# Feed-forward phase: three gather buffers, an eight-block square buffer for the last two layer-norm statistics, and a new step schedule

A Trainium2 kernel in raw Bass, reviewed for correctness before it was run.

## The reference

~~~python
import numpy as np
import jax
import jax.numpy as jnp
def _softmax(x, axis=-1):
    return jax.nn.softmax(x, axis=axis)
def _gelu(x):
    return jax.nn.gelu(x, approximate=True)
def _silu(x):
    return jax.nn.silu(x)
def _sigmoid(x):
    return jax.nn.sigmoid(x)
def _layernorm(x, axis=-1, eps=1e-05):
    m = jnp.mean(x, axis=axis, keepdims=True)
    v = jnp.var(x, axis=axis, keepdims=True)
    return (x - m) / jnp.sqrt(v + eps)
def _scatter_add(tgt, idx, src, axis=0):
    return tgt.at[idx].add(src)
def _segment_sum(src, seg, n):
    return jax.ops.segment_sum(src, seg, n)
kernel_name = 'mk_audio_tower_d1_tok_audfeat4096_r4_b67b80'
def setup_inputs(seed: int=0):
    np.random.seed(seed)
    _w = jnp.asarray
    def _rec_inputs():
        import jax
        import jax.numpy as jnp
        _rk = jax.random.key(seed)
        x = -0.000392918 + 0.999932 * jax.random.normal(jax.random.fold_in(_rk, 1), (32, 256, 256), jnp.float32)
        return x
    x = _rec_inputs()
    def _L0_tok_setup():
        import jax, jax.numpy as jnp
        import numpy as np
        STRIDE = 4
        HEADS = 8
        KSIZE = 5
        PAD_L = 4
        def _layernorm(x, g, b, eps=1e-05):
            mu = jnp.mean(x, axis=-1, keepdims=True)
            var = jnp.mean((x - mu) ** 2, axis=-1, keepdims=True)
            return (x - mu) * jax.lax.rsqrt(var + eps) * g + b
        key = jax.random.key(seed)
        ks = jax.random.split(key, 6)
        B, T, C = (8, 512, 256)
        D = 1024
        x = jax.random.normal(ks[0], (B, T, C), dtype=jnp.float32)
        W_proj = jax.random.normal(ks[1], (C * STRIDE, D), dtype=jnp.float32) * 0.02
        b_proj = jnp.zeros((D,), dtype=jnp.float32)
        ln_g = jnp.ones((D,), dtype=jnp.float32)
        ln_b = jnp.zeros((D,), dtype=jnp.float32)
        W_wgen = jax.random.normal(ks[2], (D, HEADS * KSIZE), dtype=jnp.float32) * 0.02
        b_wgen = jnp.zeros((HEADS * KSIZE,), dtype=jnp.float32)
        W_ff = jax.random.normal(ks[3], (D, D), dtype=jnp.float32) * 0.02
        b_ff = jnp.zeros((D,), dtype=jnp.float32)
        return {'x': x, 'W_proj': W_proj, 'b_proj': b_proj, 'ln_g': ln_g, 'ln_b': ln_b, 'W_wgen': W_wgen, 'b_wgen': b_wgen, 'W_ff': W_ff, 'b_ff': b_ff}
    _L0_tok_all = _L0_tok_setup()
    _L0_tok_in = {k: v for k, v in _L0_tok_all.items() if k in ('W_proj', 'b_proj', 'ln_g', 'ln_b', 'W_wgen', 'b_wgen', 'W_ff', 'b_ff')}
    del _L0_tok_all
    def _L0_attn_setup():
        import jax, jax.numpy as jnp
        import numpy as np
        B, S, HIDDEN = (2, 512, 1024)
        TP = 2
        PART = HIDDEN // TP
        NUM_HEADS = 16 // TP
        HEAD_DIM = PART // NUM_HEADS
        MASKED_BIAS = -10000.0
        key = jax.random.key(seed)
        k_x, k_wq, k_bq, k_wo, k_bo = jax.random.split(key, 5)
        x = jax.random.normal(k_x, (B, S, HIDDEN), dtype=jnp.float32)
        w_qkv = jax.random.normal(k_wq, (3 * PART, HIDDEN), dtype=jnp.float32) * 0.02
        b_qkv = jax.random.normal(k_bq, (3 * PART,), dtype=jnp.float32) * 0.02
        w_o = jax.random.normal(k_wo, (HIDDEN, PART), dtype=jnp.float32) * 0.02
        b_o = jax.random.normal(k_bo, (HIDDEN,), dtype=jnp.float32) * 0.02
        return {'x': x, 'w_qkv': w_qkv, 'b_qkv': b_qkv, 'w_o': w_o, 'b_o': b_o}
    _L0_attn_all = _L0_attn_setup()
    _L0_attn_in = {k: v for k, v in _L0_attn_all.items() if k in ('w_qkv', 'b_qkv', 'w_o', 'b_o')}
    del _L0_attn_all
    def _L0_ffn_setup():
        import jax, jax.numpy as jnp
        import numpy as np
        B, L, H, Dh, M = (4, 512, 16, 64, 256)
        D = H * Dh
        key = jax.random.key(seed)
        kx, ku, kd, kp = jax.random.split(key, 4)
        x = jax.random.normal(kx, (B, L, D), dtype=jnp.float32)
        up = jax.random.normal(ku, (H, Dh, M), dtype=jnp.float32)
        down = jax.random.normal(kd, (H, M, Dh), dtype=jnp.float32)
        perm = jax.random.permutation(kp, D)
        return {'x': x, 'up': up, 'down': down, 'perm': perm}
    _L0_ffn_all = _L0_ffn_setup()
    _L0_ffn_in = {k: v for k, v in _L0_ffn_all.items() if k in ('up', 'down', 'perm')}
    del _L0_ffn_all
    return {'x': x, 'L0_tok_W_proj': _L0_tok_in['W_proj'], 'L0_tok_b_proj': _L0_tok_in['b_proj'], 'L0_tok_ln_g': _L0_tok_in['ln_g'], 'L0_tok_ln_b': _L0_tok_in['ln_b'], 'L0_tok_W_wgen': _L0_tok_in['W_wgen'], 'L0_tok_b_wgen': _L0_tok_in['b_wgen'], 'L0_tok_W_ff': _L0_tok_in['W_ff'], 'L0_tok_b_ff': _L0_tok_in['b_ff'], 'L0_attn_w_qkv': _L0_attn_in['w_qkv'], 'L0_attn_b_qkv': _L0_attn_in['b_qkv'], 'L0_attn_w_o': _L0_attn_in['w_o'], 'L0_attn_b_o': _L0_attn_in['b_o'], 'L0_ffn_up': _L0_ffn_in['up'], 'L0_ffn_down': _L0_ffn_in['down'], 'L0_ffn_perm': _L0_ffn_in['perm']}
def reference(x, L0_tok_W_proj, L0_tok_b_proj, L0_tok_ln_g, L0_tok_ln_b, L0_tok_W_wgen, L0_tok_b_wgen, L0_tok_W_ff, L0_tok_b_ff, L0_attn_w_qkv, L0_attn_b_qkv, L0_attn_w_o, L0_attn_b_o, L0_ffn_up, L0_ffn_down, L0_ffn_perm):
    import jax
    import jax.numpy as jnp
    def _L0_tok_ref(x, W_proj, b_proj, ln_g, ln_b, W_wgen, b_wgen, W_ff, b_ff):
        import jax, jax.numpy as jnp
        import numpy as np
        STRIDE = 4
        HEADS = 8
        KSIZE = 5
        PAD_L = 4
        def _layernorm(x, g, b, eps=1e-05):
            mu = jnp.mean(x, axis=-1, keepdims=True)
            var = jnp.mean((x - mu) ** 2, axis=-1, keepdims=True)
            return (x - mu) * jax.lax.rsqrt(var + eps) * g + b
        B, T, C = x.shape
        folded_T = T // STRIDE
        xf = x[:, :folded_T * STRIDE].reshape(B, folded_T, C * STRIDE)
        h = xf @ W_proj + b_proj
        D = h.shape[-1]
        R = D // HEADS
        res = h
        y = _layernorm(h, ln_g, ln_b)
        w = (y @ W_wgen + b_wgen).reshape(B, folded_T, HEADS, KSIZE)
        w = jax.nn.softmax(w, axis=-1)
        yp = jnp.pad(y, ((0, 0), (PAD_L, 0), (0, 0)))
        taps = jnp.stack([yp[:, k:k + folded_T] for k in range(KSIZE)], axis=0)
        taps = taps.reshape(KSIZE, B, folded_T, HEADS, R)
        conv = jnp.einsum('kbthr,bthk->bthr', taps, w).reshape(B, folded_T, D)
        out = res + jax.nn.relu(conv @ W_ff + b_ff)
        return out
    def _L0_attn_ref(x, w_qkv, b_qkv, w_o, b_o):
        import jax, jax.numpy as jnp
        import numpy as np
        B, S, HIDDEN = (2, 512, 1024)
        TP = 2
        PART = HIDDEN // TP
        NUM_HEADS = 16 // TP
        HEAD_DIM = PART // NUM_HEADS
        MASKED_BIAS = -10000.0
        b, s, _ = x.shape
        qkv = x @ w_qkv.T + b_qkv
        q, k, v = jnp.split(qkv, 3, axis=-1)
        def to_heads(a):
            return a.reshape(b, s, NUM_HEADS, HEAD_DIM).transpose(0, 2, 1, 3)
        q, k, v = (to_heads(q), to_heads(k), to_heads(v))
        scores = jnp.einsum('bhfc,bhtc->bhft', k, q)
        causal = jnp.triu(jnp.ones((s, s), dtype=bool))
        scores = jnp.where(causal[None, None], scores, MASKED_BIAS)
        attn = jax.nn.softmax(scores, axis=-2)
        vals = jnp.einsum('bhft,bhfc->bhtc', attn, v)
        vals = vals.transpose(0, 2, 1, 3).reshape(b, s, PART)
        out = vals @ w_o.T + b_o
        return out
    def _L0_ffn_ref(x, up, down, perm):
        import jax, jax.numpy as jnp
        import numpy as np
        B, L, H, Dh, M = (4, 512, 16, 64, 256)
        D = H * Dh
        b, l, Dm = x.shape
        h, d = (up.shape[0], up.shape[1])
        unperm = jnp.argsort(perm)
        t = x.reshape(b * l, Dm)
        t = t[:, perm]
        t = t.reshape(b * l, h, d)
        t = jnp.einsum('bhd,hdm->bhm', t, up)
        t = jax.nn.gelu(t, approximate=False)
        t = jnp.einsum('bhm,hmd->bhd', t, down)
        t = t.reshape(b * l, h * d)
        t = t[:, unperm]
        out = t.reshape(b, l, Dm)
        return out
    h = _L0_tok_ref(x, L0_tok_W_proj, L0_tok_b_proj, L0_tok_ln_g, L0_tok_ln_b, L0_tok_W_wgen, L0_tok_b_wgen, L0_tok_W_ff, L0_tok_b_ff)
    h = h + _L0_attn_ref(_layernorm(h, axis=-1), L0_attn_w_qkv, L0_attn_b_qkv, L0_attn_w_o, L0_attn_b_o)
    h = h + _L0_ffn_ref(_layernorm(h, axis=-1), L0_ffn_up, L0_ffn_down, L0_ffn_perm)
    return h
_drawn_inputs = setup_inputs
def setup_inputs(seed=0):
    import zlib
    import numpy as np
    out = dict(_drawn_inputs(seed))
    spreads = {'L0_tok_b_proj': (0.0, 0.1),
     'L0_tok_ln_g': (1.0, 0.2),
     'L0_tok_ln_b': (0.0, 0.1),
     'L0_tok_b_wgen': (0.0, 0.1),
     'L0_tok_b_ff': (0.0, 0.1)}
    factors = {'L0_attn_b_qkv': 2.821}
    for name, (base, spread) in spreads.items():
        noise = np.random.default_rng([zlib.crc32(name.encode()), seed]).standard_normal(out[name].shape)
        drawn = base * np.exp(spread * noise) if base else spread * noise
        out[name] = jnp.asarray(drawn.astype(out[name].dtype))
    for name, factor in factors.items():
        out[name] = (out[name] * factor).astype(out[name].dtype)
    return out
~~~

## The kernel before

This version passed the check below.

Parts that the change does not touch are left out, as marked.

~~~python
import concourse.bass as bass
from concourse import mybir
from contextlib import ExitStack
BATCH, FRAMES, CHANNELS, STRIDE = 32, 256, 256, 4
SEQ = FRAMES // STRIDE
D = CHANNELS * STRIDE
TOKENS = BATCH * SEQ
P = 128
KB = D // P
N = 512
CH = TOKENS // N
TILES = N // P
TAPS, CONV_HEADS = 5, 8
LOGITS = TAPS * CONV_HEADS
PART = 512
HEAD = 64
PAIRS = PART // P
FF_HEADS, FF_IN, FF_MID = 16, 64, 256
FFB = 2 * FF_MID // P
EPS = 1e-5
MASKED = -10000.0
B_PROJ, LN_G, LN_B, B_FF, B_O, B_Q, B_K, B_V, B_GEN = 0, 8, 16, 24, 32, 40, 44, 48, 52
VECS = 53
UNITS = TILES * CONV_HEADS
ROW = P + TAPS - 1
BAND = SEQ * (ROW + 1) + SEQ
def audio_tower(nc, x_t, w_proj, w_ff, w_gen, w_qkv_t, w_o_t, up, down, vecs, perm, *outs):
    F32, F32R, I32, U8 = mybir.dt.float32, mybir.dt.float32r, mybir.dt.int32, mybir.dt.uint8
    ALU, ACT, AX = mybir.AluOpType, mybir.ActivationFunctionType, mybir.AxisListType
    h0_s = nc.dram_tensor("h0_s", [CH, P, KB * N], F32, kind="Internal").ap()
    h1_s = nc.dram_tensor("h1_s", [CH, P, KB * N], F32, kind="Internal").ap()
    vals_s = nc.dram_tensor("vals_s", [CH, P, PAIRS * N], F32, kind="Internal").ap()
    h2_s = [nc.dram_tensor(f"h2_s{c}", [D, N], F32, kind="Internal").ap() for c in range(CH)]
    stat_s = nc.dram_tensor("stat_s", [2 * CH, 2, N], F32, kind="Internal").ap()
    band_s = nc.dram_tensor("band_s", [CH, UNITS * BAND], F32, kind="Internal").ap()
    ctx = ExitStack()
    with ctx:
        base = (nc.sbuf_base + 63) // 64 * 64
        def place(name, shape, dt, at):
            return nc.alloc_sbuf_tensor_at(name, shape, dt, offset=base + at)
        def sem(name):
            return ctx.enter_context(nc.semaphore(name))
        KIB = 1024
        R1, R2, CONST = 0, 64 * KIB, 128 * KIB
        STAGE = CONST + 7 * KIB
        LNT = STAGE + 8 * KIB
        E = LNT + 10 * KIB
# ... lines 48 to 82 left out
        mean_t = place("mean_t", [P, N], F32, E + 52 * KIB)
        db0 = place("db0", [P, KB, N], F32, R2 + 32 * KIB)
        band0 = place("band0", [P, UNITS // 2, P], F32, R2 + 48 * KIB)
        wf_h = place("wf_h", [P, KB, D], F32R, R2)
        wf_l = place("wf_l", [P, KB, D], F32R, R2 + 32 * KIB)
        db_late = place("db_late", [P, KB, N], F32, R1)
        db_next = place("db_next", [P, KB, N], F32, R1 + 16 * KIB)
        db = [db0, db_next, db_next, db_late]
        cv_h = place("cv_h", [P, KB, N], F32R, R1 + 32 * KIB)
        cv_l = place("cv_l", [P, KB, N], F32R, R1 + 48 * KIB)
        yt = place("yt", [P, 2, N], F32, E)
        ar = place("ar", [P, 2, N // 2], F32, E + 8 * KIB)
# ... lines 95 to 100 left out
        res = place("res", [P, 2, N], F32, E + 46 * KIB)
        fo = [place(f"fo{i}", [P, N], F32, at)
              for i, at in enumerate((E + 50 * KIB, E + 52 * KIB, LNT + 2 * KIB, LNT + 4 * KIB))]
        sq0 = place("sq0", [P, 2, N], F32, E + 32 * KIB)
        dc = place("dc", [P, KB, N], F32, R1 + 16 * KIB)
        vv = place("vv", [P, TILES, PART], F32, R1)
        wk_h = place("wk_h", [P, KB, PART], F32R, R1 + 32 * KIB)
        wk_l = place("wk_l", [P, KB, PART], F32R, R1 + 48 * KIB)
        wv_h = place("wv_h", [P, KB, PART], F32R, R2)
        wv_l = place("wv_l", [P, KB, PART], F32R, R2 + 16 * KIB)
        wq_h = place("wq_h", [P, KB, PART], F32R, R2 + 32 * KIB)
        wq_l = place("wq_l", [P, KB, PART], F32R, R2 + 48 * KIB)
        xc_h = place("xc_h", [P, KB, N], F32R, E)
        xc_l = place("xc_l", [P, KB, N], F32R, E + 16 * KIB)
        qk = place("qk", [P, 2, N], F32, E + 32 * KIB)
        pr = place("pr", [P, 2, N // 2], F32, E + 40 * KIB)
        pt = place("pt", [P, 2, N // 2], F32, E + 44 * KIB)
        vo = place("vo", [P, N], F32, E + 52 * KIB)
        wo_h = place("wo_h", [P, PAIRS, D], F32R, R2)
        wo_l = place("wo_l", [P, PAIRS, D], F32R, R2 + 16 * KIB)
        vs_h = place("vs_h", [P, PAIRS, N], F32R, R1 + 16 * KIB)
        vs_l = place("vs_l", [P, PAIRS, N], F32R, R1 + 24 * KIB)
        vs = place("vs", [P, PAIRS, N], F32, E + 16 * KIB)
        vs0 = place("vs0", [P, PAIRS, N], F32, LNT)
        h2 = [place(f"h2_{i}", [P, KB, N], F32, E + 32 * i * KIB) for i in range(2)]
        up_f = place("up_f", [P, KB, FF_MID], F32, R1)
        dn_f = place("dn_f", [P, KB * FFB, FF_IN], F32, R1 + 32 * KIB)
        gt = [place(f"gt{i}", [P, FFB, N], F32, at) for i, at in enumerate((R2, R1 + 40 * KIB))]
        hg = place("hg", [P, 2 * KB, N], F32, R2 + 16 * KIB)
        dd = place("dd", [P, KB, N], F32, R2 + 48 * KIB)
        mtd = [place(f"mtd{i}", [P, N], F32, at) for i, at in enumerate((E + 48 * KIB, R2 + 8 * KIB))]
        rtd = [place(f"rtd{i}", [P, N], F32, at) for i, at in enumerate((E + 50 * KIB, R2 + 10 * KIB))]
        bank = [ctx.enter_context(nc.psum_tensor(f"bank{i}", [P, N], F32)) for i in range(8)]
        LN_BANK = 6
        const_ld = sem("const_ld")
        masks_ok = sem("masks_ok")
        stage_ld = [sem(f"stage_ld{i}") for i in range(4)]
        w_hi = sem("w_hi")
        w_lo_v = sem("w_lo_v")
        w_lo_g = sem("w_lo_g")
        wg_ok = sem("wg_ok")
        wg_mm, wg_cent, wg_hi, wg_lo = sem("wg_mm"), sem("wg_cent"), sem("wg_hi"), sem("wg_lo")
        zero_ok, band_zeroed = sem("zero_ok"), [sem(f"band_zeroed{c}") for c in range(CH)]
        a_ld = [sem(f"a_ld{k}") for k in range(KB)]
        a_hi, a_lo, a_used, a_mm, a_ev = (sem(s) for s in ("a_hi", "a_lo", "a_used", "a_mm", "a_ev"))
        a_st = [sem(f"a_st{g}") for g in range(2)]
        ln_sum, ln_vac, ln_mean, ln_d, ln_sq, ln_var, ln_std, ln_rstd = (
            sem(s) for s in ("ln_sum", "ln_vac", "ln_mean", "ln_d", "ln_sq", "ln_var", "ln_std", "ln_rstd"))
        st_copied, mean_st, rstd_st = sem("st_copied"), sem("mean_st"), sem("rstd_st")
        b_ld, y_cent = [sem(f"b_ld{n}") for n in range(CH)], sem("y_cent")
# ... lines 151 to 160 left out
        c_ld, xc_sc, xc_hi, xc_lo, xc_used = (sem(s) for s in ("c_ld", "xc_sc", "xc_hi", "xc_lo", "xc_used"))
        v_mm, v_ev, qk_mm, q_ev, k_ev = (
            sem(s) for s in ("v_mm", "v_ev", "qk_mm", "q_ev", "k_ev"))
        s_mm, s_masked, s_max, s_sub, s_exp, s_sum, s_rec, s_norm = (
            sem(s) for s in ("s_mm", "s_masked", "s_max", "s_sub", "s_exp", "s_sum", "s_rec", "s_norm"))
# ... lines 166 to 213 left out
        U_PROJ, U_FF, U_V, U_QK, U_O, U_END = 0, 16, 32, 40, 56, 64
# ... lines 215 to 224 left out
        def unit_load(e, u):
            if u >= 4:
                who = 0 if units[u - 4][3] == "v" else 1
                e.wait_ge((w_lo_v, w_lo_g)[who], lo_before[who][u - 3])
            src = units[u][0]
            e.dma_start(stage[:, u % 4, :], src).then_inc(stage_ld[u % 4], 16)
        def slot_count(u):
            return 16 * (u // 4 + 1)
        def unit_views(u):
            return stage[:, u % 4, :], units[u][1], units[u][2]
        def unit_hi(act, u):
            act.wait_ge(stage_ld[u % 4], slot_count(u))
            st, h, _ = unit_views(u)
            act.activation(h, st, ACT.Copy).then_inc(w_hi, 1)
        def unit_lo(e, u):
            e.wait_ge(w_hi, u + 1)
            e.wait_ge(stage_ld[u % 4], slot_count(u))
            st, h, l = unit_views(u)
            e.tensor_tensor(l, st, h.bitcast(F32), ALU.subtract)\
             .then_inc(w_lo_v if units[u][3] == "v" else w_lo_g, 1)
        def split3(pe, o, w_hl, x_hl, start, stop):
            (wh, wl), (xh, xl) = w_hl, x_hl
            pe.matmul(o, wh, xh, start=start, stop=False)
            pe.matmul(o, wh, xl, start=False, stop=False)
            return pe.matmul(o, wl, xh, start=False, stop=stop)
        def ln_sum_pool(g, L, blk):
            g.tensor_tensor(acc[:, :], blk(0), blk(1), ALU.add).then_inc(ln_sum, 1)
# ... lines 252 to 254 left out
        def ln_mean_pe(pe, L):
            since(pe, ln_sum, L, 7, 7)
            since(pe, ln_std, L - 1, 1, 1)
            pe.matmul(bank[LN_BANK][:, :], mean_w[:, :], acc[:, :], start=True, stop=True).then_inc(ln_mean, 1)
        def ln_center_dve(v, L, k, src, dst):
            if k == 0:
                since(v, ln_mean, L, 1, 1)
            v.tensor_tensor(dst, src, bank[LN_BANK][:, :], ALU.subtract).then_inc(ln_d, 1)
        def ln_square_act(act, L, k, d):
            since(act, ln_d, L, 8, k + 1)
            if k >= 2:
                since(act, ln_vac, L, 7, max(1, k - 2))
            act.activation(squares(L)[:, k % 2, :], d, ACT.Square).then_inc(ln_sq, 1)
        def squares(L):
            return sq0 if isinstance(L, int) and L in (CH - 1, CH) else sq
        def ln_var_add(g, L, k):
            since(g, ln_sq, L, 8, k + 1)
            if k > 1:
                since(g, ln_vac, L, 7, k - 1)
            t = squares(L)
            g.tensor_tensor(vacc[:, :], t[:, 0, :] if k == 1 else vacc[:, :], t[:, k % 2, :],
                            ALU.add).then_inc(ln_vac, 1)
        def ln_var_pool(g, L):
            for k in range(1, KB):
                ln_var_add(g, L, k)
        def ln_var_pe(pe, L):
            since(pe, ln_vac, L, 7, 7)
            since(pe, ln_d, L, 8, 8)
            pe.matmul(bank[LN_BANK][:, :], mean_w[:, :], vacc[:, :], start=True, stop=True).then_inc(ln_var, 1)
        def ln_std_act(act, L, last_scale):
            since(act, ln_var, L, 1, 1)
            last_scale(act)
            act.activation(rstd[:, :], bank[LN_BANK][:, :], ACT.Sqrt, bias=eps[:, 0:1]).then_inc(ln_std, 1)
        def ln_rstd_dve(v, L):
            since(v, ln_std, L, 1, 1)
            v.reciprocal(rstd[:, :], rstd[:, :]).then_inc(ln_rstd, 1)
            since(v, ln_rstd, L, 1, 1)
        def stat_sum_pool(g, L, k, blk):
            if k > 1:
                since(g, ln_sum, L, 7, k - 1)
            g.tensor_tensor(acc[:, :], blk(0) if k == 1 else acc[:, :], blk(k), ALU.add).then_inc(ln_sum, 1)
        def stat_copy_act(act, L, S):
            since(act, mean_st, S - 1, 16, 16)
            since(act, ln_d, L - 1, 8, 8)
            since(act, ln_mean, L, 1, 1)
            act.activation(mean_t[:, :], bank[LN_BANK][:, :], ACT.Copy).then_inc(st_copied, 1)
        def stat_center(e, L, S, k, src):
            if k == 0:
                since(e, st_copied, S, 1, 1)
            if k >= 2:
                since(e, ln_vac, L, 7, max(1, k - 2))
            e.tensor_tensor(sq[:, k % 2, :], src, mean_t[:, :], ALU.subtract).then_inc(ln_d, 1)
        def stat_square_act(act, L, k):
            since(act, ln_d, L, 8, k + 1)
            act.activation(sq[:, k % 2, :], sq[:, k % 2, :], ACT.Square).then_inc(ln_sq, 1)
        def stat_mean_pe(pe, L):
            since(pe, ln_sum, L, 7, 7)
            pe.matmul(bank[LN_BANK][:, :], mean_w[:, :], acc[:, :], start=True, stop=True).then_inc(ln_mean, 1)
        def stat_var_pe(pe, L, S, b=LN_BANK):
            since(pe, ln_vac, L, 7, 7)
            since(pe, st_copied, S, 1, 1)
            for t in range(TILES):
                if L < CH:
                    tokens = vacc[:, t * P:(t + 1) * P]
                else:
                    tokens = vacc[:, :].rearrange("q (p t) -> q t p", t=TILES)[:, t, :]
                mm = pe.matmul(bank[b][:, t:t + 1], tokens, mean_w[:, 0:1],
                               start=True, stop=True)
            mm.then_inc(ln_var, 1)
        def stat_std_act(act, L, b=LN_BANK):
            since(act, ln_var, L, 1, 1)
            since(act, rstd_st, (L - CH - 1 if L >= 2 * CH else L) - 1, 16, 16)
            if L < CH:
# ... lines 328 to 334 left out
        def _(sp):
# ... lines 336 to 353 left out
            def stat_store(S, i):
                if i == 0:
                    sp.wait_ge(st_copied, S + 1)
                    sp.dma_start(stat_s[S, 0:1, :], mean_t[0:1, :]).then_inc(mean_st, 16)
                else:
                    sp.wait_ge(ln_rstd, S + 1 if S < CH - 1 else S + CH + 2)
# ... lines 360 to 383 left out
            def band_skew(n):
                sp.wait_ge(sm5, n * 8 + 8)
                sp.wait_ge(band_zeroed[n], 16)
                for s in range(2):
                    dst = band_s[n].rearrange("(u n) -> u n", u=UNITS)[:, s * SEQ:s * SEQ + SEQ * (ROW + 1)]
                    dst = dst.rearrange("u (q n) -> q u n", q=SEQ)[:, :, 0:TAPS]
                    sp.dma_start(dst, wk5[s * SEQ:(s + 1) * SEQ, :, :]).then_inc(skewed, 16)
            def band_load(n):
                sp.wait_ge(skewed, 32 * (n + 1))
# ... lines 393 to 466 left out
            def vs_load(c):
                if c == 0:
                    sp.wait_ge(xc_sc, 8 * CH)
                elif c == 1:
                    sp.wait_ge(qk_mm, 8 * CH)
                else:
                    sp.wait_ge(vs_lo, 4 * c)
                sp.wait_ge(vo_st, 16 * 4 * (c + 1))
                sp.dma_start((vs0 if c == 0 else vs)[:, :, :], vals_s[c]).then_inc(vs_ld, 16)
            def h2_load(c):
                if c == 0:
                    sp.wait_ge(qk_mm, 8 * CH)
                elif c == 1:
                    sp.wait_ge(pv_mm, PAIRS * CH)
                else:
                    sp.wait_ge(ln_d, 8 * (2 * CH + c - 1))
                for g in range(2):
                    if c >= 2:
# ... lines 485 to 513 left out
            def d_stat_load(n):
# ... lines 515 to 518 left out
                if n >= 2:
                    sp.wait_ge(xd_sc, 8 * (n - 1))
                sp.dma_start(mtd[n % 2][:, :], stat_s[CH - 1 + n, 0].partition_broadcast(P)).then_inc(d_ld[n % 2], 16)
                sp.dma_start(rtd[n % 2][:, :], stat_s[CH - 1 + n, 1].partition_broadcast(P)).then_inc(d_ld[n % 2], 16)
            for c in range(CH):
# ... lines 524 to 543 left out
            for k in range(KB):
                sp.wait_ge(d_st[k], 16 * CH)
        @block.gpsimd
        def _(g):
# ... lines 548 to 602 left out
                    unit_lo(g, u)
            with g.Fori(1, CH) as n:
                c_sum(n)
                ln_var_pool(g, n + CH)
                since(g, ln_rstd, n + CH, 1, 1)
                for k in range(KB):
                    g.tensor_tensor(dc[:, k, :], dc[:, k, :], rstd[:, :], ALU.mult).then_inc(xc_sc, 1)
            g.wait_ge(v_mm, 4 * CH)
            for u in range(U_O, U_END):
                unit_lo(g, u)
            def o_sum(c):
                for k in range(1, SUM_SPLIT):
                    g.wait_ge(o_ev, 8 * c + k + 1)
                    stat_sum_pool(g, 2 * CH + c, k, lambda i: h2[c % 2][:, i, :])
            def gather(n, ks=range(KB)):
                for half in range(2):
                    g.wait_ge(o_st[n % 2][half], 16 * (n // 2 + 1))
                if n == 1:
                    g.wait_ge(o_mm, 8 * CH)
                for k in ks:
                    if n >= 2:
                        g.wait_ge(d_st[k], 16 * (n - 1))
                    g.indirect_dma_start(out=hg[:, hg_block(n) + k, :], out_offset=None, in_=h2_s[n],
                                         in_offset=bass.IndirectOffsetOnAxis(ap=rows[:, k:k + 1], axis=0))\
                     .then_inc(g_ld[n % 2][k], 16)
            def scatter(c, k):
                g.wait_ge(d_ev, 8 * c + k + 1)
                g.indirect_dma_start(out=outs[c],
                                     out_offset=bass.IndirectOffsetOnAxis(ap=rows[:, k:k + 1], axis=0),
                                     in_=hg[:, hg_block(c) + k, :], in_offset=None).then_inc(d_st[k], 16)
            g.wait_ge(const_ld, 32)
            o_sum(0)
            for c in range(1, CH):
                if c == 2:
                    gather(0, range(4))
                if c == 3:
                    gather(0, range(4, KB))
                if c < CH - 1:
                    ln_var_pool(g, 2 * CH + c - 1)
                o_sum(c)
            gather(1)
            for s in range(CH * KB + 1):
                for i, steps in enumerate(CENTERS):
                    for k in steps.get(s - 1, ()):
                        if k > 0:
                            ln_var_add(g, 3 * CH - 2 + i, k)
                if s > 0:
                    scatter((s - 1) // KB, (s - 1) % KB)
                n, k = divmod(s - GATHER_AFTER, KB)
                if 0 <= n < CH - 2:
                    gather(n + 2, [k])
            for k in range(KB):
                g.wait_ge(d_st[k], 16 * CH)
        @block.scalar
        def _(act):
            act.dma_start(wg_raw[:, :, :], w_gen.rearrange("(k p) n -> p k n", p=P)).then_inc(wg_ok, 16)
            def a_high(c, k):
                since(act, a_ld[k], c, 16, 16)
                released(act, c - 1, k, KB, a_used, a_mm)
                act.activation(xa_h[:, k, :], xs[:, k, :], ACT.Copy).then_inc(a_hi, 1)
            for k in range(KB):
                unit_hi(act, U_PROJ + k)
# ... lines 665 to 667 left out
            def a_evac(c, ms):
                for m in ms:
                    since(act, a_st[m // 4], c, 16, 0)
                    if c > 0:
                        act.wait_ge(ln_d, 8 * (c - 1) + m + 1)
                        act.wait_ge(yr_lo, 8 * (c - 1) + m + 1)
                    act.wait_ge(a_mm, 8 * c + m + 1)
                    act.activation(ho[:, m, :], bank[m][:, :], ACT.Identity,
                                   bias=vec[:, B_PROJ + m:B_PROJ + m + 1]).then_inc(a_ev, 1)
            def y_high(n, k, src):
                since(act, yr_used, n, 8, k - 1)
                act.activation(yr_h[:, k % 2, :], src[:, k, :], ACT.Copy).then_inc(yr_hi, 1)
            def gate_logits(n):
                since(act, yr_used, n, 8, 8)
# ... lines 682 to 764 left out
            def b_step(c, ahead):
                first = c == 0
                if first:
# ... lines 768 to 770 left out
                    act.wait_ge(mean_st, 16 * (CH - 1))
                    act.wait_ge(ln_vac, 7 * (CH - 1))
                if c == 1:
                    ln_std_act(act, CH - 1, lambda e: None)
# ... lines 775 to 839 left out
            def vs_high(c, ks):
                for k in ks:
                    since(act, vs_ld, c, 16, 16)
                    released(act, c - 1, k, PAIRS, vs_used, o_mm)
                    src = vs0 if c == 0 else vs
                    act.activation(vs_h[:, k, :], src[:, k, :], ACT.Copy).then_inc(vs_hi, 1)
            c_values(0, range(TILES))
            for u in range(U_V + 16, U_O):
# ... lines 848 to 890 left out
            for c in range(CH):
                if c > 0:
                    L = 2 * CH + c - 1
# ... lines 894 to 896 left out
                    for k in range(KB if c < CH - 1 else 0):
                        stat_square_act(act, L, k)
                if c + 1 < CH:
                    vs_high(c + 1, range(PAIRS - 1))
                if 0 < c < CH - 1:
                    stat_std_act(act, L, VAR_BANK)
                if c + 1 < CH:
                    vs_high(c + 1, [PAIRS - 1])
            def gelus(c, a):
                for i in range(FFB):
                    act.wait_ge(up_mm, 32 * c + 4 * a + i + 1)
                    if 8 * c + a > 1:
                        act.wait_ge(g_used, 4 * (8 * c + a - 2) + i + 1)
                    act.activation(gt[a % 2][:, i, :], bank[i][:, :], ACT.Gelu).then_inc(gelu_ok, 1)
            L = 3 * CH - 1
            for s in range(CH * KB):
                gelus(s // KB, s % KB)
                for i, steps in enumerate(CENTERS):
                    for k in steps.get(s, ()):
                        stat_square_act(act, L - 1 + i, k)
                if s == VAR_AT[0] + 1:
                    stat_std_act(act, L - 1, FF_VAR_BANK)
                    stat_copy_act(act, L, 2 * CH - 2)
                if s == VAR_AT[1] + 1:
                    stat_std_act(act, L, FF_VAR_BANK)
        @block.vector
        def _(v):
            def a_low(c, k):
                since(v, a_hi, c, 8, k + 1)
                v.tensor_tensor(xa_l[:, k, :], xs[:, k, :], xa_h[:, k, :].bitcast(F32),
                                ALU.subtract).then_inc(a_lo, 1)
            for k in range(KB):
                unit_lo(v, U_PROJ + k)
                a_low(0, k)
            for k in range(KB):
                unit_lo(v, U_PROJ + KB + k)
            v.wait_ge(wg_ok, 16)
            v.wait_ge(const_ld, 32)
            for k in range(KB):
                v.tensor_scalar(out=wgs[:, k, :], in0=wg_raw[:, k, :], scalar1=vec[:, LN_G + k:LN_G + k + 1],
                                scalar2=None, op0=ALU.mult).then_inc(wg_ok, 1)
            v.wait_ge(wg_mm, 1)
            v.tensor_tensor(ccol[0:LOGITS, :], bank[7][0:LOGITS, 64:65], vec[0:LOGITS, B_GEN:B_GEN + 1],
                            ALU.add).then_inc(wg_cent, 1)
            v.wait_ge(wg_ok, 16 + KB)
            v.tensor_tensor(wgs[:, :, :], wgs[:, :, :], bank[7][:, 0:LOGITS].unsqueeze(1).to_broadcast([P, KB, LOGITS]),
                            ALU.subtract).then_inc(wg_cent, 1)
            v.wait_ge(wg_cent, 1)
            v.wait_ge(masks_ok, 15)
            v.tensor_scalar(out=diagc[0:LOGITS, :], in0=ident[0:LOGITS, 0:LOGITS], scalar1=ccol[0:LOGITS, 0:1],
                            scalar2=None, op0=ALU.mult).then_inc(wg_cent, 1)
            v.wait_ge(wg_hi, 1)
            v.tensor_tensor(wg[:, :, 1, :], wgs[:, :, :], wg[:, :, 0, :].bitcast(F32), ALU.subtract).then_inc(wg_lo, 1)
            v.wait_ge(wg_mm, 2)
            v.tensor_scalar(out=c_bc[:, :], in0=bank[7][:, 128:128 + LOGITS], scalar1=float(D), scalar2=None,
                            op0=ALU.mult).then_inc(wg_lo, 1)
            def y_center(n, k):
                if k == 0:
                    v.wait_ge(b_ld[n], 48)
                v.tensor_tensor(db[n][:, k, :], db[n][:, k, :], mt[:, :], ALU.subtract).then_inc(y_cent, 1)
            def y_scale(n, k):
                since(v, y_cent, n, 8, k + 1)
                v.scalar_tensor_tensor(out=db[n][:, k, :], in0=db[n][:, k, :], scalar=vec[:, LN_G + k:LN_G + k + 1],
                                       in1=rt[:, :], op0=ALU.mult, op1=ALU.mult).then_inc(y_scaled, 1)
            def y_prep(n):
                y_center(n, 0)
                for k in range(KB):
                    if k + 1 < KB:
                        y_center(n, k + 1)
                    y_scale(n, k)
            def y_low(n, k, src):
                since(v, yr_hi, n, 8, k + 1)
                since(v, yr_used, n, 8, k - 1)
                v.tensor_tensor(yr_l[:, k % 2, :], src[:, k, :], yr_h[:, k % 2, :].bitcast(F32),
                                ALU.subtract).then_inc(yr_lo, 1)
            def gates(n):
                since(v, lgt_mm, n, 1, 1)
# ... lines 974 to 987 left out
                since(v, sm5, n, 8, 2)
                v.tensor_reduce(mx5[:, :], lg5[:, :, :], AX.X, ALU.max).then_inc(sm5, 1)
                since(v, sm5, n, 8, 3)
                v.tensor_tensor(lg5[:, :, :], lg5[:, :, :], mx5[:, :].unsqueeze(2).to_broadcast(per),
                                ALU.subtract).then_inc(sm5, 1)
                since(v, exp5, n, 1, 1)
                v.tensor_reduce(su5[:, :], lg5[:, :, :], AX.X, ALU.add).then_inc(sm5, 1)
# ... lines 995 to 1039 left out
            def b_step(c):
# ... lines 1041 to 1045 left out
                if c == 1:
                    ln_rstd_dve(v, CH - 1)
                    v.wait_ge(ln_sq, 8 * CH)
                    for k in range(KB):
                        v.tensor_tensor(db_late[:, k, :], db_late[:, k, :], rstd[:, :], ALU.mult).then_inc(xh_sc, 1)
# ... lines 1051 to 1065 left out
            def c_scale_first():
                ln_rstd_dve(v, CH)
                v.wait_ge(ln_sq, 8 * CH + 8)
                for k in range(KB):
                    v.tensor_tensor(dc[:, k, :], dc[:, k, :], rstd[:, :], ALU.mult).then_inc(xc_sc, 1)
            def xc_low(n, k):
                since(v, xc_hi, n, 8, k + 1)
                since(v, xc_sc, n, 8, k + 1)
                v.tensor_tensor(xc_l[:, k, :], dc[:, k, :], xc_h[:, k, :].bitcast(F32),
                                ALU.subtract).then_inc(xc_lo, 1)
            def c_qk(c, m):
                since(v, qk_mm, c, 8, 2 * m + 2)
                since(v, s_mm, c, 8, 2 * m)
                v.tensor_scalar(out=qk[:, 1, :], in0=bank[1][:, :], scalar1=vec[:, B_K + m:B_K + m + 1],
                                scalar2=None, op0=ALU.add).then_inc(k_ev, 1)
            def c_softmax_in(c, m):
                for j in range(2):
# ... lines 1083 to 1088 left out
                    since(v, s_masked, c, 8, i)
                    v.tensor_reduce(smax[:, j, :], view, AX.X, ALU.max).then_inc(s_max, 1)
                    since(v, s_max, c, 8, i)
                    since(v, pt_mm, c, PAIRS, m)
                    v.tensor_tensor(pr[:, j, :].rearrange("p (t n) -> p t n", t=TILES), view,
                                    smax[:, j, :].unsqueeze(2).to_broadcast([P, TILES, SEQ]),
                                    ALU.subtract).then_inc(s_sub, 1)
            def c_softmax_out(c, m):
                for j in range(2):
# ... lines 1098 to 1117 left out
            def o_low(c, ks):
                for k in ks:
                    since(v, vs_hi, c, 4, k + 1)
                    src = vs0 if c == 0 else vs
                    v.tensor_tensor(vs_l[:, k, :], src[:, k, :], vs_h[:, k, :].bitcast(F32),
                                    ALU.subtract).then_inc(vs_lo, 1)
            def c_step(c, ahead):
                later = not (isinstance(c, int) and c == 0)
# ... lines 1126 to 1153 left out
                    v.wait_ge(o_mm, 8 * c + m + 1)
                    v.scalar_tensor_tensor(out=h2[c % 2][:, m, :], in0=bank[m][:, :],
                                           scalar=vec[:, B_O + m:B_O + m + 1], in1=h2[c % 2][:, m, :],
                                           op0=ALU.add, op1=ALU.add).then_inc(o_ev, 1)
            def o_sum(c):
                for m in range(SUM_SPLIT, KB):
                    v.wait_ge(o_ev, 8 * c + m + 1)
                    v.wait_ge(ln_sum, 7 * (2 * CH + c) + m - 1)
                    v.tensor_tensor(acc[:, :], acc[:, :], h2[c % 2][:, m, :], ALU.add).then_inc(ln_sum, 1)
            def o_center(c, ks):
                for k in ks:
                    stat_center(v, 2 * CH + c, CH + c - 1, k, h2[c % 2][:, k, :])
            def d_prep(n, ks):
                for k in ks:
                    v.wait_ge(g_ld[n % 2][k], 16 * (n // 2 + 1))
                    v.wait_ge(d_ld[n % 2], 32 * (n // 2 + 1))
                    if n > 0:
                        v.wait_ge(up_mm, 32 * (n - 1) + 4 * k + 4)
                    v.tensor_tensor(dd[:, k, :], hg[:, hg_block(n) + k, :], mtd[n % 2][:, :],
                                    ALU.subtract).then_inc(d_cent, 1)
                for k in ks:
                    d_scale(n, k)
            def d_scale(n, k):
                v.wait_ge(d_cent, 8 * n + k + 1)
                v.tensor_tensor(dd[:, k, :], dd[:, k, :], rtd[n % 2][:, :], ALU.mult).then_inc(xd_sc, 1)
            for c in range(CH):
                if 0 < c < CH - 1:
                    o_center(c - 1, range(4))
                if c == CH - 1:
                    d_prep(0, range(4))
                o_evac(c, A_GROUPS[0])
                if 0 < c < CH - 1:
                    o_center(c - 1, range(4, KB))
                if c == CH - 1:
                    d_prep(0, range(4, KB))
                o_evac(c, A_GROUPS[1])
                if c + 1 < CH:
                    o_low(c + 1, range(PAIRS - 1))
                o_evac(c, A_GROUPS[2])
                o_sum(c)
                if c + 1 < CH:
                    o_low(c + 1, [PAIRS - 1])
                if 0 < c < CH - 1:
                    stat_recip_dve(v, 2 * CH + c - 1)
            def d_add(c, a):
                v.wait_ge(g_used, 32 * c + 4 * a + 4)
                dst = hg[:, hg_block(c) + a, :]
                v.tensor_tensor(dst, bank[4 + a % 2][:, :], dst, ALU.add).then_inc(d_ev, 1)
            for s in range(CH * KB):
                c, a = divmod(s, KB)
                if s > 0:
                    d_add((s - 1) // KB, (s - 1) % KB)
                n, k = divmod(s - PREP_AFTER, KB)
                if 0 <= n < CH - 1:
                    d_prep(n + 1, [k])
                for i, steps in enumerate(CENTERS):
                    o_center(CH - 2 + i, steps.get(s, ()))
                    if s == VAR_AT[i] + 2:
                        stat_recip_dve(v, 3 * CH - 2 + i)
            d_add(CH - 1, KB - 1)
        @block.tensor
        def _(pe):
            def a_group(c, g, k):
                ms = A_GROUPS[g]
                if k == 0:
# ... lines 1219 to 1343 left out
            def b_step(c, ahead):
                LATE = CH - 1
# ... lines 1346 to 1363 left out
                if c == 0:
                    pe.wait_ge(ln_d, 8 * CH)
                elif c == 1:
                    pe.wait_ge(ln_std, CH)
# ... lines 1368 to 1387 left out
            b_step(CH - 1, False)
            def c_values(c, ts, beside=None):
                if isinstance(c, int) and c == 0:
                    pe.wait_ge(ff_ev, 8 * CH)
# ... lines 1392 to 1397 left out
                for k in range(KB):
# ... lines 1399 to 1403 left out
                    for t in ts:
# ... lines 1405 to 1407 left out
                        if k == KB - 1:
                            mm.then_inc(v_mm, 1)
            def c_qk(c, m, beside=None):
                first = isinstance(c, int) and c == 0
                if m == 1 or (m == 0 and first):
# ... lines 1413 to 1417 left out
                for k in range(KB):
# ... lines 1419 to 1422 left out
                    for i, (wh, wl) in enumerate(((wq_h, wq_l), (wk_h, wk_l))):
                        mm = split3(pe, bank[i][:, :], (wh[:, k, cols], wl[:, k, cols]),
                                    (xc_h[:, k, :], xc_l[:, k, :]), k == 0, k == KB - 1)
                        if k == KB - 1:
                            mm.then_inc(qk_mm, 1)
                    if m == PAIRS - 1 and k < KB - 1:
                        mm.then_inc(xc_used, 1)
# ... lines 1430 to 1539 left out
            def ff_up(c, a, blk):
# ... lines 1541 to 1544 left out
                halves = [slice(FF_IN * j, FF_IN * (j + 1)) for j in range(2)]
                for j, r in enumerate(halves):
                    mm = pe.matmul(bank[2 * blk + j][:, :], up_f[r, a, cols], dd[r, a, :], start=True, stop=True)
                mm.then_inc(up_mm, 2)
            def ff_down(c, a, i):
# ... lines 1550 to 1562 left out
            for s in range(CH * KB):
                c, a = divmod(s, KB)
                if s + 1 < CH * KB:
                    for blk in range(2):
                        ff_up((s + 1) // KB, (s + 1) % KB, blk)
                for i in range(FFB):
                    ff_down(c, a, i)
                for i in range(2):
                    if s == VAR_AT[i]:
                        stat_var_pe(pe, 3 * CH - 2 + i, 2 * CH - 3 + i, FF_VAR_BANK)
                if s == VAR_AT[0]:
                    stat_mean_pe(pe, 3 * CH - 1)
A_GROUPS = [(0, 1, 2), (3, 4, 5), (6, 7)]
YT_BANKS, AT_BANKS, CV_BANKS = (0, 2), (1, 5), ((3, 4), (6, 7))
PT_BANK, PT_LAST = 2, 6
PV_BANK, PV_LAST = (7, 3), (7, 0)
SUM_SPLIT = 5
VAR_BANK = 3
CENTERS = ({0: (0, 1), 1: (2, 3), 2: (4, 5), 3: (6, 7)},
           {7: (0,), 8: (1, 2), 9: (3,), 10: (4, 5), 11: (6,), 12: (7,)})
VAR_AT, FF_VAR_BANK = (5, 14), 7
PREP_AFTER, GATHER_AFTER = 4, 4
def cv_banks(n, h):
    return CV_BANKS[h % 2 if n == 0 else 0]
def hg_block(n):
    return (n + 1) % 2 * KB
def kernel(**inputs):
    import numpy as np
    import concourse.bacc as bacc
    from concourse.bass_utils import run_bass_kernel_spmd
    a = {k: np.asarray(v) for k, v in inputs.items()}
    def cols(v):
        return v.reshape(-1, P).T
    arrays = {
        "x_t": a["x"].reshape(TOKENS, D).T,
        "w_proj": a["L0_tok_W_proj"],
        "w_ff": a["L0_tok_W_ff"],
        "w_gen": a["L0_tok_W_wgen"],
        "w_qkv_t": a["L0_attn_w_qkv"].T,
        "w_o_t": a["L0_attn_w_o"].T,
        "up": a["L0_ffn_up"],
        "down": a["L0_ffn_down"],
        "vecs": np.concatenate([cols(a["L0_tok_b_proj"]), cols(a["L0_tok_ln_g"]), cols(a["L0_tok_ln_b"]),
                                cols(a["L0_tok_b_ff"]), cols(a["L0_attn_b_o"]), cols(a["L0_attn_b_qkv"]),
# ... lines 1607 to 1611 left out
    for name, v in arrays.items():
        v = np.ascontiguousarray(v)
        given[name] = v
        args.append(nc.dram_tensor(name, v.shape, mybir.dt.from_np(v.dtype), kind="ExternalInput").ap())
    for c in range(CH):
        args.append(nc.dram_tensor(f"out_{c}", (D, N), mybir.dt.float32, kind="ExternalOutput").ap())
    audio_tower(nc, *args)
    r = run_bass_kernel_spmd(nc, [given], core_ids=[0])
    got = np.stack([r.results[0][f"out_{c}"].T for c in range(CH)])
    return np.ascontiguousarray(got).reshape(BATCH, SEQ, D)
~~~

## The change

The change lets the permuting gathers of the feed-forward phase start earlier. The two halves of `hg` become three separate buffers, so chunks 1 and 2 are gathered without waiting for a scatter, and only chunk 3 reuses a buffer. The statistics of the last two chunks get `sq8`, with one slot per feature block. Centering, squaring and summing can then run one step apart on the Vector, Scalar and GpSimd engines without a two-slot handshake.

~~~diff
--- before.py
+++ after.py
@@ -125,9 +125,11 @@
         h2 = [place(f"h2_{i}", [P, KB, N], F32, E + 32 * i * KIB) for i in range(2)]
         up_f = place("up_f", [P, KB, FF_MID], F32, R1)
         dn_f = place("dn_f", [P, KB * FFB, FF_IN], F32, R1 + 32 * KIB)
         gt = [place(f"gt{i}", [P, FFB, N], F32, at) for i, at in enumerate((R2, R1 + 40 * KIB))]
-        hg = place("hg", [P, 2 * KB, N], F32, R2 + 16 * KIB)
+        hg = [place(f"hg{i}", [P, KB, N], F32, at)
+              for i, at in enumerate((R2 + 32 * KIB, R1 + 48 * KIB, R2 + 16 * KIB))]
+        sq8 = place("sq8", [P, KB, N], F32, E + 16 * KIB)
         dd = place("dd", [P, KB, N], F32, R2 + 48 * KIB)
         mtd = [place(f"mtd{i}", [P, N], F32, at) for i, at in enumerate((E + 48 * KIB, R2 + 8 * KIB))]
         rtd = [place(f"rtd{i}", [P, N], F32, at) for i, at in enumerate((E + 50 * KIB, R2 + 10 * KIB))]
         bank = [ctx.enter_context(nc.psum_tensor(f"bank{i}", [P, N], F32)) for i in range(8)]
@@ -270,10 +272,10 @@
         def ln_var_add(g, L, k):
             since(g, ln_sq, L, 8, k + 1)
             if k > 1:
                 since(g, ln_vac, L, 7, k - 1)
-            t = squares(L)
-            g.tensor_tensor(vacc[:, :], t[:, 0, :] if k == 1 else vacc[:, :], t[:, k % 2, :],
+            t, at = (sq8, k) if L >= 3 * CH - 2 else (squares(L), k % 2)
+            g.tensor_tensor(vacc[:, :], t[:, 0, :] if k == 1 else vacc[:, :], t[:, at, :],
                             ALU.add).then_inc(ln_vac, 1)
         def ln_var_pool(g, L):
             for k in range(1, KB):
                 ln_var_add(g, L, k)
@@ -300,14 +302,18 @@
             act.activation(mean_t[:, :], bank[LN_BANK][:, :], ACT.Copy).then_inc(st_copied, 1)
         def stat_center(e, L, S, k, src):
             if k == 0:
                 since(e, st_copied, S, 1, 1)
-            if k >= 2:
+            if L == 3 * CH - 1:
+                since(e, ln_vac, L - 1, 7, max(1, k))
+            elif L < 3 * CH - 2 and k >= 2:
                 since(e, ln_vac, L, 7, max(1, k - 2))
-            e.tensor_tensor(sq[:, k % 2, :], src, mean_t[:, :], ALU.subtract).then_inc(ln_d, 1)
+            dst = sq8[:, k, :] if L >= 3 * CH - 2 else sq[:, k % 2, :]
+            e.tensor_tensor(dst, src, mean_t[:, :], ALU.subtract).then_inc(ln_d, 1)
         def stat_square_act(act, L, k):
             since(act, ln_d, L, 8, k + 1)
-            act.activation(sq[:, k % 2, :], sq[:, k % 2, :], ACT.Square).then_inc(ln_sq, 1)
+            d = sq8[:, k, :] if L >= 3 * CH - 2 else sq[:, k % 2, :]
+            act.activation(d, d, ACT.Square).then_inc(ln_sq, 1)
         def stat_mean_pe(pe, L):
             since(pe, ln_sum, L, 7, 7)
             pe.matmul(bank[LN_BANK][:, :], mean_w[:, :], acc[:, :], start=True, stop=True).then_inc(ln_mean, 1)
         def stat_var_pe(pe, L, S, b=LN_BANK):
@@ -617,34 +623,36 @@
             def gather(n, ks=range(KB)):
                 for half in range(2):
                     g.wait_ge(o_st[n % 2][half], 16 * (n // 2 + 1))
                 if n == 1:
+                    g.wait_ge(qk_mm, 8 * CH)
+                if n == 2:
                     g.wait_ge(o_mm, 8 * CH)
                 for k in ks:
-                    if n >= 2:
-                        g.wait_ge(d_st[k], 16 * (n - 1))
-                    g.indirect_dma_start(out=hg[:, hg_block(n) + k, :], out_offset=None, in_=h2_s[n],
+                    if n == 3:
+                        g.wait_ge(d_st[k], 16)
+                    g.indirect_dma_start(out=hg[n % 3][:, k, :], out_offset=None, in_=h2_s[n],
                                          in_offset=bass.IndirectOffsetOnAxis(ap=rows[:, k:k + 1], axis=0))\
                      .then_inc(g_ld[n % 2][k], 16)
             def scatter(c, k):
                 g.wait_ge(d_ev, 8 * c + k + 1)
                 g.indirect_dma_start(out=outs[c],
                                      out_offset=bass.IndirectOffsetOnAxis(ap=rows[:, k:k + 1], axis=0),
-                                     in_=hg[:, hg_block(c) + k, :], in_offset=None).then_inc(d_st[k], 16)
+                                     in_=hg[c % 3][:, k, :], in_offset=None).then_inc(d_st[k], 16)
             g.wait_ge(const_ld, 32)
             o_sum(0)
             for c in range(1, CH):
                 if c == 2:
                     gather(0, range(4))
                 if c == 3:
                     gather(0, range(4, KB))
+                    gather(1)
                 if c < CH - 1:
                     ln_var_pool(g, 2 * CH + c - 1)
                 o_sum(c)
-            gather(1)
             for s in range(CH * KB + 1):
                 for i, steps in enumerate(CENTERS):
-                    for k in steps.get(s - 1, ()):
+                    for k in steps.get(s - 2, ()):
                         if k > 0:
                             ln_var_add(g, 3 * CH - 2 + i, k)
                 if s > 0:
                     scatter((s - 1) // KB, (s - 1) % KB)
@@ -911,9 +919,9 @@
             L = 3 * CH - 1
             for s in range(CH * KB):
                 gelus(s // KB, s % KB)
                 for i, steps in enumerate(CENTERS):
-                    for k in steps.get(s, ()):
+                    for k in steps.get(s - 1, ()):
                         stat_square_act(act, L - 1 + i, k)
                 if s == VAR_AT[0] + 1:
                     stat_std_act(act, L - 1, FF_VAR_BANK)
                     stat_copy_act(act, L, 2 * CH - 2)
@@ -1168,9 +1176,9 @@
                     v.wait_ge(g_ld[n % 2][k], 16 * (n // 2 + 1))
                     v.wait_ge(d_ld[n % 2], 32 * (n // 2 + 1))
                     if n > 0:
                         v.wait_ge(up_mm, 32 * (n - 1) + 4 * k + 4)
-                    v.tensor_tensor(dd[:, k, :], hg[:, hg_block(n) + k, :], mtd[n % 2][:, :],
+                    v.tensor_tensor(dd[:, k, :], hg[n % 3][:, k, :], mtd[n % 2][:, :],
                                     ALU.subtract).then_inc(d_cent, 1)
                 for k in ks:
                     d_scale(n, k)
             def d_scale(n, k):
@@ -1196,9 +1204,9 @@
                 if 0 < c < CH - 1:
                     stat_recip_dve(v, 2 * CH + c - 1)
             def d_add(c, a):
                 v.wait_ge(g_used, 32 * c + 4 * a + 4)
-                dst = hg[:, hg_block(c) + a, :]
+                dst = hg[c % 3][:, a, :]
                 v.tensor_tensor(dst, bank[4 + a % 2][:, :], dst, ALU.add).then_inc(d_ev, 1)
             for s in range(CH * KB):
                 c, a = divmod(s, KB)
                 if s > 0:
@@ -1578,15 +1586,13 @@
 PV_BANK, PV_LAST = (7, 3), (7, 0)
 SUM_SPLIT = 5
 VAR_BANK = 3
 CENTERS = ({0: (0, 1), 1: (2, 3), 2: (4, 5), 3: (6, 7)},
-           {7: (0,), 8: (1, 2), 9: (3,), 10: (4, 5), 11: (6,), 12: (7,)})
-VAR_AT, FF_VAR_BANK = (5, 14), 7
-PREP_AFTER, GATHER_AFTER = 4, 4
+           {8: (0, 1), 9: (2, 3), 10: (4, 5), 11: (6, 7)})
+VAR_AT, FF_VAR_BANK = (6, 14), 7
+PREP_AFTER, GATHER_AFTER = 4, 2
 def cv_banks(n, h):
     return CV_BANKS[h % 2 if n == 0 else 0]
-def hg_block(n):
-    return (n + 1) % 2 * KB
 def kernel(**inputs):
     import numpy as np
     import concourse.bacc as bacc
     from concourse.bass_utils import run_bass_kernel_spmd
~~~

## The check

The check is the build for the chip, then a run in the instruction-level simulator with its race detector on. The run must end, and the outputs must be finite and agree with the reference within bounds. The ways it can end:

A. it passes
B. a data race: two accesses to the same memory (SBUF, PSUM or DRAM) that nothing orders, a PSUM bank conflict among them
C. a semaphore race: a wait that different increments can meet, or an increment or clear that is not ordered with a wait and can change what the wait sees
D. deadlock or hang: instructions wait on each other for ever, whether the build finds the cycle, the simulator stops, or the run times out
E. NaN or inf turns up in an output or on the way
F. wrong values: finite, but they differ from the reference by more than the check allows
G. a read of memory that was never written or still holds another tile's data, or an access out of bounds
H. the build refuses the kernel: no space, an operand or instruction that the hardware rules do not allow, or a check of the builder such as low-precision accumulation
I. the chip stops the program with an error

## The review, before the run

**Placement: safe.**
- `hg[0]` is R2+32..48K, `hg[1]` R1+48..64K, `hg[2]` R2+16..32K and `sq8` E+16..32K. None overlaps `up_f`, `dn_f`, `gt`, `dd`, `mtd`, `rtd` or `h2`.
- `hg[1]` covers `wk_l`, and `gather(1)` waits `qk_mm, 8 * CH`.
- `hg[2]` covers `wo_l`, and `gather(2)` waits `o_mm, 8 * CH`.
- `sq8` covers `vs`. Vector writes it only after its own `o_low(3)`, which waited `vs_hi`, and after `o_evac(3)`, whose `o_mm` waits cover those reads through `vs_lo`.

**`sq8` ordering: safe.** L is 10 and 11. The second round waits `since(e, ln_vac, L - 1, 7, max(1, k))`, which is the add that consumed slot k.

**Schedule: no cycle found.**
- For L=10, centers run at s=0..3, squares at 1..4 and adds at 2..5. PE variance is at 6, std at 7 and reciprocal at 8.
- For L=11, centers run at 8..11, squares at 9..12 and adds at 10..13. PE variance is at 14.
- `mean_t`, bank 6, bank 7 and `vacc` stay ordered through `st_copied`, `ln_d` and `ln_var`.

**`g_ld`: safe.**
- `gather(2, k)` follows a scatter that waited `d_ev`. Vector's `d_prep(0)` waits precede that increment.
- `gather(3, k)` at s=10+k follows `d_ev` ≥ 10+k, while `d_prep(1, k)` ran at s=4+k.

**Least trusted: `ln_var_add`.**
- The new line is `t, at = (sq8, k) if L >= 3 * CH - 2 else (squares(L), k % 2)`.
- This helper is not only called with Python integers. The attention phase has `with g.Fori(1, CH) as n:` and calls `ln_var_pool(g, n + CH)`, so there L is a run-time loop expression.
- The old code went through `squares`, which guards with `isinstance(L, int) and L in (CH - 1, CH)`. Other helpers in the kernel guard the same way, for example `first = isinstance(c, int) and c == 0`. The new comparison has no guard.
- Comparing a run-time value may give a condition meant for a run-time If, not a Python bool. If its truth value is refused, the build stops here.
- If the condition is simply truthy, GpSimd sums `sq8`, which is `xc_l` in that phase.
  - Those reads look ordered by `c_ld` and `xc_sc`, so no data race results.
  - If those reads are let through, the variance becomes the mean of unsquared low parts. Chunk 1 is scaled by about 1/sqrt(1e-5) ≈ 316.
  - Chunk 2 then sums low parts enlarged by that factor. Many of its means fall below -1e-5, and the Sqrt gets a negative input.

**Second fault: `d_st`.**
- `if n == 3: g.wait_ge(d_st[k], 16)` is meant to prove that `scatter(0, k)` has finished reading `hg[0][:, k, :]`.
- `scatter(0, k)` is issued at s=1+k and `scatter(1, k)` at s=9+k. With `GATHER_AFTER = 2`, `gather(3, k)` is issued at s=10+k.
- Two scatters worth 32 increments may then be in flight on one semaphore, and a mix can reach 16. The Trainium skill's DMA page ("DMA: Bandwidth & Descriptors") warns that two DMAs in flight on one semaphore can meet a wait early, and that one queue does not order completions.
- The old code waited 16 at `gather(2, k)`, s=4+k, before `scatter(1, k)` was issued. It then waited 32 at s=12+k, before `scatter(2, k)` at s=17+k, so each wait asked for everything issued so far.
- The new code has no d_st wait before `scatter(1, k)`. If the build gets through and the attention values are right, a semaphore race should be reported here.

**Shapes and numerics.** `hg[n % 3][:, k, :]` and `sq8[:, k, :]` are both [128, 512] fp32, and every slot is written before it is read. The arithmetic for integer L is unchanged.

The build reaches the unguarded comparison before anything runs, so it comes first. The semaphore reuse is the next most likely failure.

Chances: A 0.07, B 0.04, C 0.30, D 0.01, E 0.11, F 0.06, G 0.01, H 0.40, I 0.00.

Forecast: H.

## The result

The version failed with a semaphore race.

~~~text
SemaphoreRace: Pool (I-1441) waits for semaphore $239 d_st0 >= 16, which can be met by Pool (I-1330) (incremented it to 16) and also by Pool (I-1424) (incremented it to 32): on hardware the wait may pass after either.
~~~

## The repair

A later version passed the same check. Against the failing version:

~~~diff
--- before.py
+++ after.py
@@ -623,19 +623,19 @@
             def gather(n, ks=range(KB)):
                 for half in range(2):
                     g.wait_ge(o_st[n % 2][half], 16 * (n // 2 + 1))
                 if n == 1:
                     g.wait_ge(qk_mm, 8 * CH)
                 if n == 2:
                     g.wait_ge(o_mm, 8 * CH)
                 for k in ks:
                     if n == 3:
-                        g.wait_ge(d_st[k], 16)
+                        g.wait_ge(d_st[k], 32)
                     g.indirect_dma_start(out=hg[n % 3][:, k, :], out_offset=None, in_=h2_s[n],
                                          in_offset=bass.IndirectOffsetOnAxis(ap=rows[:, k:k + 1], axis=0))\
                      .then_inc(g_ld[n % 2][k], 16)
             def scatter(c, k):
                 g.wait_ge(d_ev, 8 * c + k + 1)
                 g.indirect_dma_start(out=outs[c],
                                      out_offset=bass.IndirectOffsetOnAxis(ap=rows[:, k:k + 1], axis=0),
                                      in_=hg[c % 3][:, k, :], in_offset=None).then_inc(d_st[k], 16)
             g.wait_ge(const_ld, 32)
@@ -1583,19 +1583,19 @@
 A_GROUPS = [(0, 1, 2), (3, 4, 5), (6, 7)]
 YT_BANKS, AT_BANKS, CV_BANKS = (0, 2), (1, 5), ((3, 4), (6, 7))
 PT_BANK, PT_LAST = 2, 6
 PV_BANK, PV_LAST = (7, 3), (7, 0)
 SUM_SPLIT = 5
 VAR_BANK = 3
 CENTERS = ({0: (0, 1), 1: (2, 3), 2: (4, 5), 3: (6, 7)},
            {8: (0, 1), 9: (2, 3), 10: (4, 5), 11: (6, 7)})
 VAR_AT, FF_VAR_BANK = (6, 14), 7
-PREP_AFTER, GATHER_AFTER = 4, 2
+PREP_AFTER, GATHER_AFTER = 4, 5
 def cv_banks(n, h):
     return CV_BANKS[h % 2 if n == 0 else 0]
 def kernel(**inputs):
     import numpy as np
     import concourse.bacc as bacc
     from concourse.bass_utils import run_bass_kernel_spmd
     a = {k: np.asarray(v) for k, v in inputs.items()}
     def cols(v):
         return v.reshape(-1, P).T
~~~

## Which parts matter

Each of these was run through the same check:

- only the part of the repair at lines 632 to 632 (from `g.wait_ge(d_st[k], 16)`) of the failing version: passed the check
- only the part of the repair at lines 1592 to 1592 (from `PREP_AFTER, GATHER_AFTER = 4, 2`) of the failing version: passed the check

## Why

**The fault.** `d_st[k]` is one semaphore per feature block. Every `scatter(c, k)` adds 16 to it. The failing version has one mid-loop wait on it, in `gather`:

`if n == 3: g.wait_ge(d_st[k], 16)`

That wait stands for "`scatter(0, k)` has finished with `hg[0][:, k, :]`", the block that `gather(3, k)` overwrites. By itself, a count of 16 shows this only if no other scatter of block k has been issued.

The Pool loop places these as follows.
- `scatter((s - 1) // KB, (s - 1) % KB)` puts `scatter(0, k)` at s = 1+k, `scatter(1, k)` at s = 9+k and `scatter(2, k)` at s = 17+k.
- With `GATHER_AFTER = 2`, `divmod(s - GATHER_AFTER, KB)` puts `gather(2, k)` at s = 2+k and `gather(3, k)` at s = 10+k.

For block 0 the order is `scatter(0, 0)` at 1, `scatter(1, 0)` at 9, then the wait for 16 at 10. Two increments of 16 have been issued and neither was waited for. The printed lines contain no other mid-loop wait on `d_st`; the final ones ask for `16 * CH`. So the message's rise to 16 is `scatter(0, 0)`, its rise to 32 is `scatter(1, 0)`, and the waiter is `gather(3, [0])`.

The earlier version was safe because each wait asked for all that had been issued. It waited for 16 at s = 4+k, before `scatter(1, k)`, and for 32 at s = 12+k, before `scatter(2, k)`. With a third buffer, `gather(2, k)` needs no scatter, so the first wait went away and the second fell to 16.

**The repair.** Each changed line passes alone.

`g.wait_ge(d_st[k], 32)` is a cure with either schedule. `gather(3, k)` comes after `scatter(1, k)` and before `scatter(2, k)`, so 32 is everything issued and only the full set meets it. The price is that it also waits for `scatter(1, k)`, whose buffer it does not touch.

`GATHER_AFTER = 5` alone keeps the wait at 16 and moves `gather(3, k)` to s = 13+k. `scatter(1, k)` is still issued first, so the two increments alone look as before. One chain fits the pass:
- Vector runs `d_prep(2, k)` at its step 12+k, which waits on `g_ld` for `gather(2, k)`. Pool issued that gather after `scatter(0, k)`.
- Vector's `d_add` at step 13+k raises `d_ev`, and the scatter Pool issues at s = 13+k waits for that value just before `gather(3, k)`.

If completion of `gather(2, k)` implies that of the earlier `scatter(0, k)`, the wait for 16 is already met on arrival. In the failing version Pool at s = 10 depends on Vector only up to `d_add` at step 10, and `d_prep(2, 0)` comes at step 12, so the chain is missing.

**Not settled.** No run shows whether the checker uses this chain, or passes the wait because the second scatter was issued longer before. A schedule of 4 with the wait at 16 lacks the chain for block 0, so a pass there would show that the chain is not needed; a failure would not settle it (not run). Nor is it settled whether the schedule change alone is a full cure, or depends on an order that the code does not state.

The `sq8` and `CENTERS` changes and the edited `ln_var_add` have nothing to do with the fault. The repair leaves them as they were and the check passes.

## On a chip

Nothing shows that it did harm, but the wait could be met early: the Trainium skill's page "DMA: Bandwidth & Descriptors" says each of 16 engines posts its own +1, and that two DMAs in flight on one semaphore can meet a wait before the earlier one has landed. Here some engines could post for both scatters while another still had to read `hg[0]` for `scatter(0, k)`; whether `gather(3, k)` could then overwrite that block is not shown. An engine would have to lag by about eight loop steps, so it is probably rare, but no chip run is shown.

## The review in hindsight

The review named the cause but chose another letter. Its `d_st` paragraph gives the steps 1+k, 9+k and 10+k, the two increments in flight, and why the old code was safe. The message confirms it.

The step that went wrong is "The build reaches the unguarded comparison before anything runs, so it comes first." The build does reach that line first, but ranking it as the failure rests on "If its truth value is refused", which was never established. The `isinstance` guards in `squares` and `c_qk` suggest that some helpers take loop values. They do not show that `L >= 3 * CH - 2` is refused, or evaluated wrongly. The failing version got through the build, and the repaired one passes with that line unchanged. The printed code could not settle how a loop value compares. The `d_st` count needed only printed lines, so it deserved the larger chance.

## What to carry to other kernels

When a buffer is added to a ring, recount every wait on the semaphores that guard reuse. For each wait for 16·m, check how many DMAs can have been issued on that semaphore by the time the wait runs; if more than m can, look for another wait that proves the first m done. Removing an intermediate wait, or moving the reuse later than the next DMA on the same semaphore, can break such a wait although the awaited value names the right DMA. Waiting for the whole issued total passed here with no change of schedule.
